# A change to a kernel

A Trainium2 kernel in raw Bass. Each change is traced through the code before it is run; then its result is given, and at the end why.

## The inputs

From the reference program:

~~~python
kernel_name = 'mk_decoder_preln_d2_seqx_r8_73dbb5'
~~~

The reference program's inputs, by name, type and shape:

~~~text
x: float32 [16, 56, 256]
ctx_2048: float32 [16, 1500, 256]
mask_BxSx4224_bf0: bool [16, 56, 528]
L0_attn_W_qkv: float32 [8192, 256]
L0_attn_W_z: float32 [4096, 256]
L0_attn_W_b: float32 [32, 256]
L0_attn_W_a: float32 [32, 256]
L0_attn_conv_w: float32 [8192, 4]
L0_attn_dt_bias: float32 [32]
L0_attn_A_log: float32 [32]
L0_attn_norm_w: float32 [128]
L0_attn_W_out: float32 [256, 4096]
L0_xattn_wq: float32 [256, 256]
L0_xattn_wk: float32 [256, 256]
L0_xattn_wv: float32 [256, 256]
L0_xattn_wo: float32 [256, 256]
L0_ffn_gate_w: float32 [8, 256]
L0_ffn_w1: float32 [8, 512, 256]
L0_ffn_w2: float32 [8, 256, 512]
L0_ffn_w3: float32 [8, 512, 256]
L1_attn_Wq: float32 [256, 256]
L1_attn_bq: float32 [256]
L1_attn_Wk: float32 [128, 256]
L1_attn_bk: float32 [128]
L1_attn_Wv: float32 [128, 256]
L1_attn_bv: float32 [128]
L1_attn_Wo: float32 [256, 256]
L1_attn_bo: float32 [256]
L1_attn_rand_matrix: float32 [8, 16]
L1_xattn_Wq: float32 [256, 2048]
L1_xattn_Wk: float32 [256, 512]
L1_xattn_Wv: float32 [256, 512]
L1_xattn_Wo: float32 [2048, 256]
L1_xattn_q_norm_w: float32 [128]
L1_xattn_k_norm_w: float32 [128]
L1_ffn_W_r: float32 [8, 256]
L1_ffn_b_r: float32 [8]
L1_ffn_W1: float32 [1024, 256]
L1_ffn_b1: float32 [1024]
L1_ffn_W2: float32 [256, 1024]
L1_ffn_b2: float32 [256]
L1_ffn_A1: float32 [8, 8, 256]
L1_ffn_B1: float32 [8, 1024, 8]
L1_ffn_A2: float32 [8, 8, 1024]
L1_ffn_B2: float32 [8, 256, 8]
~~~

## The kernel

This version passes the check below. Parts that the changes do not touch are left out, as marked.

~~~python
from collections import namedtuple
from contextlib import ExitStack
import numpy as np
import concourse.bass as bass
from concourse import mybir
F32 = mybir.dt.float32
F32R = mybir.dt.float32r
ALU = mybir.AluOpType
ACT = mybir.ActivationFunctionType
AX = mybir.AxisListType
BATCH, SEQ, HID = 16, 56, 256
PAIRS = BATCH // 2
PT = 2 * SEQ
TOK = BATCH * SEQ
HALF = TOK // 2
# ... lines 16 to 19 left out
NK, DK, NV, KC = 16, 128, 32, 4
# ... lines 21 to 24 left out
SYS = PAIRS * GV
UNITS = PAIRS * GV // 4
BLK = SEQ // 2
# ... lines 28 to 36 left out
AH, AHKV, AD = 16, 8, 16
AF = AD // 2
QKH = AH + AHKV
# ... lines 40 to 44 left out
def sb(nc, ctx, name, shape, dt=F32):
    return ctx.enter_context(nc.sbuf_tensor(f"{name}_sb", list(shape), dt))
# ... lines 47 to 52 left out
def sems(nc, ctx, tag, names, pairs="", slots=""):
# ... lines 54 to 58 left out
def load_constants(nc, k, t):
    with ExitStack() as ctx:
# ... lines 61 to 68 left out
        def _(pool):
            nc.gpsimd.memset(k.ones[:], 1.0).then_inc(s.filled, 1)
            nc.gpsimd.memset(k.minus_half[:], -0.5).then_inc(s.filled, 1)
            nc.gpsimd.memset(k.half[:], 0.5).then_inc(s.filled, 1)
# ... lines 73 to 82 left out
def layernorm(nc, k, tag, loads, early=(), keep=None):
    with ExitStack() as ctx:
# ... lines 85 to 93 left out
        def _(sp):
            for dst, src in loads:
                sp.dma_start(dst, src).then_inc(s.loaded, 16)
            for dst, src, landed in early:
                sp.dma_start(dst, src).then_inc(landed, 16)
            sp.wait_ge(s.loaded, 16 * len(loads))
        @block.vector
        def _(dve):
# ... lines 102 to 112 left out
            for b in (1, 3):
                dve.wait_ge(s.turned, b + 1)
                nc.vector.tensor_copy(k.xnT[:, b % CC, (b // CC) * HALF:(b // CC + 1) * HALF],
                                      ps[:, b, 0:HALF]).then_inc(s.copied, 1)
# ... lines 117 to 131 left out
        def _(act):
            for b in (0, 2):
                act.wait_ge(s.turned, b + 1)
                nc.scalar.copy(k.xnT[:, b % CC, (b // CC) * HALF:(b // CC + 1) * HALF],
                               ps[:, b, 0:HALF]).then_inc(s.copied, 1)
# ... lines 137 to 139 left out
def gdn_gates(nc, k, t, gdn):
    with ExitStack() as ctx:
# ... lines 142 to 156 left out
        s = sems(nc, ctx, "gg", "product expb onep a_ready absa expa lna rate dt_ready done")
        block = ctx.enter_context(nc.Block())
        psv = ps[0:PT, 0, :].rearrange("q (p n) -> q p n", p=PAIRS)
        @block.tensor
        def _(pe):
            for p in range(PAIRS):
                for c in range(CC):
                    last = nc.tensor.matmul(psv[:, p, :], k.xnT[:, c, p * PT:(p + 1) * PT], wba[:, c, :],
                                            start=(c == 0), stop=(c == CC - 1))
            last.then_inc(s.product, 1)
        @block.scalar
        def _(act):
            act.wait_ge(s.product, 1)
            nc.scalar.activation(exp_b[:], psv[:, :, 0:NV], ACT.Exp, scale=-1.0).then_inc(s.expb, 1)
            nc.scalar.activation(rate[:], rows[:, NV:2 * NV], ACT.Exp).then_inc(s.rate, 1)
            act.wait_ge(s.absa, 1)
            nc.scalar.activation(exp_a[:], absa[:], ACT.Exp, scale=-1.0).then_inc(s.expa, 1)
            act.wait_ge(s.expa, 1)
            nc.scalar.activation(ln_a[:], exp_a[:], ACT.Ln, bias=1.0).then_inc(s.lna, 1)
        @block.vector
        def _(dve):
            dve.wait_ge(s.expb, 1)
            nc.vector.tensor_tensor(a[:], psv[:, :, NV:2 * NV],
                                    rows[:, 0:NV].unsqueeze(1).broadcast_to([PT, PAIRS, NV]), ALU.add)\
                .then_inc(s.a_ready, 1)
            dve.wait_ge(s.a_ready, 1)
            nc.vector.scalar_tensor_tensor(out=absa[:], in0=a[:], scalar=-1.0, in1=a[:],
                                           op0=ALU.mult, op1=ALU.max).then_inc(s.absa, 1)
            dve.wait_ge(s.expb, 1)
            nc.vector.tensor_scalar_add(onep[:], exp_b[:], 1.0).then_inc(s.onep, 1)
            dve.wait_ge(s.onep, 1)
            nc.vector.reciprocal(k.beta[:], onep[:]).then_inc(s.done, 1)
            dve.wait_ge(s.lna, 1)
            nc.vector.scalar_tensor_tensor(out=dt[:], in0=a[:], scalar=0.0, in1=ln_a[:],
                                           op0=ALU.max, op1=ALU.add).then_inc(s.dt_ready, 1)
            dve.wait_ge(s.dt_ready, 1)
            dve.wait_ge(s.rate, 1)
            nc.vector.scalar_tensor_tensor(out=k.logdecay[:], in0=dt[:], scalar=-1.0,
                                           in1=rate[:].unsqueeze(1).broadcast_to([PT, PAIRS, NV]),
                                           op0=ALU.mult, op1=ALU.mult).then_inc(s.done, 1)
            dve.wait_ge(s.done, 2)
def gdn_project(nc, k, t, grp, s, ctx):
# ... lines 199 to 205 stand in the diff
    nk = sb(nc, ctx, "gp_nk", [PT, PAIRS])
    proj = pb(nc, ctx, "gp_proj", 4)
    psk = pb(nc, ctx, "gp_psk", 2)
    psv = pb(nc, ctx, "gp_psv", 2)
    block = ctx.enter_context(nc.Block())
# ... lines 211 to 216 stand in the diff
    @block.sync
    def _(sp):
        for h in range(1, GK):
            if h >= 2:
                sp.wait_ge(s.conv_done, 4 * (grp * GK + h - 1))
            sp.dma_start(w[h % 2][:], t["gdn_w"][grp * GK + h]).then_inc(s.w_in[h % 2], 16)
    @block.tensor
    def _(pe):
# ... lines 225 to 234 stand in the diff
            pe.wait_ge(s.squared, 2 * n + which + 1)
            pe.wait_ge(s.v_done, 4 * n)
            for p in range(PAIRS):
                last = nc.tensor.matmul(psv[0:PT, 1, which * PAIRS + p:which * PAIRS + p + 1],
                                        sq[:, which, p * PT:(p + 1) * PT], k.ones[:, 0:1],
                                        start=True, stop=True)
            if which == 1:
                last.then_inc(s.ssq, 1)
        def products(h, n, quads):
            for gp in quads:
                pe.wait_ge(s.gm_done, 4 * n + (gp - 1 if gp >= 2 else 0))
                for e in range(2):
                    p = 2 * gp + e
                    last = nc.tensor.matmul(psk[0:PT, gp % 2, e * 2 * PT:(e + 1) * 2 * PT],
                                            conv[:, h % 2, 0, p * PT:(p + 1) * PT],
                                            conv[:, h % 2, 0:2, p * PT:(p + 1) * PT], start=True, stop=True)
                last.then_inc(s.kq_done, 1)
        def turn_values(h, n, tiles):
            for q in tiles:
                pe.wait_ge(s.conv_done, 4 * n + 3 + q // 2)
                if q == 1:
                    pe.wait_ge(s.nsq_ready, n + 1)
                pe.wait_ge(s.v_done, 4 * n + (q - 1 if q >= 2 else 0))
                for e in range(HPAIRS):
                    p = (q % 2) * HPAIRS + e
                    last = nc.tensor.transpose(psv[0:PT, q % 2, e * 128:(e + 1) * 128],
                                               conv[:, h % 2, 2 + q // 2, p * PT:(p + 1) * PT], k.ident[:])
                last.then_inc(s.v_turned[h % 2], 1)
        for new, old, n in heads():
            for part in range(4):
                for e in range(2):
                    if new is not None:
                        project(new, n, 2 * part + e)
                    if old is not None and part == 0:
                        norms(old, n - 1, e)
                if old is not None:
                    if part < 2:
                        products(old, n - 1, (2 * part, 2 * part + 1))
                    else:
                        turn_values(old, n - 1, (2 * part - 4, 2 * part - 3))
    @block.scalar
    def _(act):
        for h in range(GK):
            n = grp * GK + h
            if h >= 2:
                act.wait_ge(s.kq_done, 4 * (n - 1))
# ... lines 281 to 306 stand in the diff
            dve.wait_ge(s.roots, 2 * n)
            nc.vector.tensor_scalar_max(nsq[:], psv[0:PT, 1, 0:2 * PAIRS].rearrange("q (w p) -> q w p", w=2),
                                        1e-24).then_inc(s.nsq_ready, 1)
            dve.wait_ge(s.nsq_ready, n + 1)
            nc.vector.reciprocal(k.rnk2[:, h, :], nsq[:, 0, :]).then_inc(s.rnk2, 1)
        def mask(h, n, quads):
            for gp in quads:
                dve.wait_ge(s.kq_done, 4 * n + gp + 1)
                nc.vector.tensor_tensor(k.gmtt[:, h * PAIRS * 2 * PT:(h + 1) * PAIRS * 2 * PT]
                                        .rearrange("q (p w) -> q p w", p=PAIRS)[:, 2 * gp:2 * gp + 2, :],
                                        psk[0:PT, gp % 2, 0:4 * PT].rearrange("q (e w) -> q e w", e=2),
                                        k.kqmask[:].unsqueeze(1).broadcast_to([PT, 2, 2 * PT]),
                                        ALU.mult).then_inc(s.gm_done, 1)
        def values(h, n, tiles):
            dve.wait_ge(s.roots, 2 * n + 2)
            for q in tiles:
                dve.wait_ge(s.v_turned[h % 2], 4 * (grp * 2 + h // 2) + q + 1)
                nc.vector.tensor_tensor(k.v[:, h * VPK + q // 2, (q % 2) * HPAIRS:(q % 2 + 1) * HPAIRS, :],
# ... lines 325 to 332 stand in the diff
                    if part == 0:
                        norms(old, n - 1)
                    if part < 2:
                        mask(old, n - 1, (2 * part, 2 * part + 1))
                    else:
                        values(old, n - 1, (2 * part - 4, 2 * part - 3))
                if new is not None:
                    convolve(new, n, part)
    @block.gpsimd
    def _(pool):
        for new, old, n in heads():
            if old is not None:
                pool.wait_ge(s.nsq_ready, n)
                pool.wait_ge(s.v_done, 4 * (n - 1))
                nc.gpsimd.tensor_tensor(nk[:], nsq[:, 0, :], k.half[0:PT, 0:PAIRS], ALU.pow).then_inc(s.roots, 1)
                nc.gpsimd.tensor_tensor(k.rnq[:, old, :], nsq[:, 1, :], k.minus_half[0:PT, 0:PAIRS],
                                        ALU.pow).then_inc(s.roots, 1)
            if new is not None:
                pool.wait_ge(s.ssq, n)
                for which in range(2):
                    pool.wait_ge(s.conv_done, 4 * n + which + 1)
                    nc.gpsimd.tensor_tensor(sq[:, which, :], conv[:, new % 2, which, :], conv[:, new % 2, which, :],
                                            ALU.mult).then_inc(s.squared, 1)
class ContextValues:
    SLOTS = 3
    def __init__(self, nc, k, t, s, ctx, tag, ps, first, tiles_before):
        self.nc, self.k, self.t, self.s, self.ps = nc, k, t, s, ps
        self.first, self.first_piece, self.before = *first, tiles_before
        self.w = sb(nc, ctx, f"{tag}_wv", [128, CC, XKV * XD])
        self.raw = sb(nc, ctx, f"{tag}_vraw", [128, self.SLOTS, CC, 256])
        self.stage = sb(nc, ctx, f"{tag}_vstage", [128, 2, XKV * XD])
    def load_weights(self, sp):
        sp.dma_start(self.w[:], self.t["x_wv"]).then_inc(self.s.v_w, 16)
    def load(self, act, y):
        if y >= self.SLOTS:
            act.wait_ge(self.s.v_ps, self.before + 2 * (y - self.SLOTS + 1))
        act.dma_start(self.raw[:, y % self.SLOTS], self.t["c_pieces"][self.first_piece + y]).then_inc(self.s.v_raw[y % self.SLOTS], 16)
    def product(self, pe, x, uses_before):
        y = x // 2
        slot = y % self.SLOTS
        if x % 2 == 0:
            pe.wait_ge(self.s.v_raw[slot], uses_before * 16 + 16 * (y // self.SLOTS + 1))
        if x >= 2:
            pe.wait_ge(self.s.v_staged, self.before + x - 1)
        for c in range(CC):
            last = self.nc.tensor.matmul(self.ps[:, x % 2, :], self.raw[:, slot, c, x % 2 * KT:x % 2 * KT + 128],
                                         self.w[:, c, :], start=(c == 0), stop=(c == CC - 1))
        last.then_inc(self.s.v_ps, 1)
    def evict(self, act, x, tiles):
# ... lines 382 to 384 left out
        self.nc.scalar.copy(self.stage[:, x % 2, :], self.ps[:, x % 2, :]).then_inc(self.s.v_staged, 1)
# ... lines 386 to 393 left out
def gdn_systems_and_solve(nc, k, t, grp, s, ctx):
# ... lines 395 to 398 left out
    prod = sb(nc, ctx, "gv_prod", [2 * SYS, 2, BLK, BLK])
# ... lines 400 to 412 left out
    def return_systems(eng, half):
        eng.wait_ge(s.t_out[half], 16 * (grp + 1))
        eng.wait_ge(s.zeroed, grp + 1)
        for b in range(2):
            r0 = half * SEQ + b * BLK
            eng.dma_start(k.tt[r0:r0 + BLK, :, r0:r0 + BLK],
                          k.scratch_t[half, b].rearrange("m r c -> r m c")).then_inc(s.t_in, 16)
    @block.sync
    def _(sp):
# ... lines 422 to 424 left out
        for part in range(4):
# ... lines 426 to 428 left out
            for half in range(2):
                for b in range(2):
                    r0 = half * SEQ + b * BLK
                    sp.dma_start(k.scratch_a[half, b, m].rearrange("m r c -> r m c"),
                                 k.apt[r0:r0 + BLK, 0, m, r0:r0 + BLK]).then_inc(s.a_out, 16)
        sp.wait_ge(s.a_out, 256 * (grp + 1))
        for half in range(2):
            sp.dma_start(flat(asys[half * SYS:(half + 1) * SYS]),
                         k.scratch_a[half].rearrange("b m r c -> m b (r c)")).then_inc(s.a_in, 16)
        sp.wait_ge(s.z, upto(PAIRS - 1))
        sp.dma_start(wz, t["gdn_wz"][grp][:, :, 512:1024]).then_inc(s.wz_in, 16)
        sp.wait_ge(s.solved, (BLK - 1) * (grp + 1))
        for half in range(2):
            sp.dma_start(k.scratch_t[half].rearrange("b m r c -> m b (r c)"),
                         flat(tsys[half * SYS:(half + 1) * SYS])).then_inc(s.t_out[half], 16)
        return_systems(sp, 0)
    @block.gpsimd
    def _(pool):
# ... lines 447 to 452 left out
        nc.gpsimd.memset(tsys[:], 0.0).then_inc(s.t_zero, 1)
        pool.wait_ge(s.t_zero, 2 * grp + 1)
# ... lines 455 to 457 left out
        nc.gpsimd.tensor_tensor(flat(tsys[:])[:, :, 0:BLK * BLK:BLK + 1], ones, ones, ALU.mult).then_inc(s.t_zero, 1)
        nc.gpsimd.memset(k.gmtt[:], 0.0).then_inc(s.zeroed, 1)
        made.finish(pool, TILES)
        pool.wait_ge(s.t_in, 64 * (grp + 1))
    @block.tensor
    def _(pe):
# ... lines 464 to 472 left out
        for q in range(2):
            pe.wait_ge(s.wz_in, 32 * grp + 16 * (q + 1))
            for p in range(PAIRS):
# ... lines 476 to 478 left out
                for c in range(CC):
                    last = nc.tensor.matmul(ps[0:PT, u % 2, :], k.xnT[:, c, p * PT:(p + 1) * PT], wz[:, c, :],
# ... lines 481 to 485 left out
    def _(act):
        for y in range(made.SLOTS):
            made.load(act, y)
        act.wait_ge(s.lead, 3 * grp + 2)
# ... lines 490 to 505 left out
    def _(dve):
        nc.vector.memset(dec[0][:, :, 0:1], 1.0).then_inc(s.lead, 1)
        nc.vector.memset(dec[1][:, :, 0:1], 1.0).then_inc(s.lead, 1)
        nc.vector.tensor_tensor(cs[:].rearrange("q p (h e) -> q p h e", e=VPK),
                                k.beta[:, :, bass.ds(grp * GV, GV)].rearrange("q p (h e) -> q p h e", e=VPK),
                                k.rnk2[:].rearrange("q h p -> q p h").unsqueeze(3)
                                .broadcast_to([PT, PAIRS, GK, VPK]), ALU.mult).then_inc(s.lead, 1)
        with dve.Fori(0, PAIRS) as p:
            for j in range(2):
                dve.wait_ge(s.lead, 3 * grp + 3)
# ... lines 516 to 526 left out
        dve.wait_ge(s.a_in, 32 * (grp + 1))
        nc.vector.tensor_copy(aturn, asys[:].rearrange("m b j c -> m b c j")).then_inc(s.a_turned, 1)
        dve.wait_ge(s.t_zero, 2 * grp + 2)
        dve.wait_ge(s.a_turned, grp + 1)
        for c in range(1, BLK):
            if c > 1:
                dve.wait_ge(s.solved, (BLK - 1) * grp + c - 1)
            nc.vector.tensor_tensor(prod[:, :, 0:c, 0:c], tsys[:, :, 0:c, 0:c],
                                    aturn[:, :, c, 0:c].unsqueeze(2).broadcast_to([2 * SYS, 2, c, c]),
                                    ALU.mult).then_inc(s.prod, 1)
            dve.wait_ge(s.prod, (BLK - 1) * grp + c)
            nc.vector.tensor_reduce(tsys[:, :, 0:c, c], prod[:, :, 0:c, 0:c], AX.X, ALU.add)\
                .then_inc(s.solved, 1)
def gdn_output(nc, k, t, grp, s, ctx):
# ... lines 541 to 557 left out
    Y, R, W, O, T, OUT = (0, 1), (2, 3), 4, 5, 6, 7
# ... lines 559 to 633 left out
    def _(act):
        for i in range(UNITS + 6):
            u = i
            if u < UNITS:
# ... lines 638 to 640 left out
                nc.scalar.copy(y[:, u % 3, :], ps[0:PT, Y[u % 2], :]).then_inc(s.y_ready, 1)
# ... lines 642 to 646 left out
            if u == 0:
                act.wait_ge(s.wo_in, 16 * grp + 16)
                nc.scalar.mul(wo[:], wo[:], k.normw[:]).then_inc(s.wo_scaled, 1)
            u = i - 5
            if 0 <= u < UNITS:
# ... lines 652 to 654 left out
                nc.scalar.copy(ogT[:, u % 2, :], ps[:, T, 0:4 * PT]).then_inc(s.ogT, 1)
# ... lines 656 to 682 left out
                nc.vector.tensor_tensor(w[:], ps[0:PT, W, :], y[:, u % 3, :], ALU.add).then_inc(s.w_ready, 1)
            u = i - 3
            if 0 <= u < UNITS:
                dve.wait_ge(s.osq, upto(u))
                dve.wait_ge(s.mean, upto(u - 1))
                nc.vector.tensor_reduce(ssq[:], quad(osq[:]), AX.X, ALU.add).then_inc(s.ssq_o, 1)
                dve.wait_ge(s.ogn, upto(u - 1))
                nc.vector.tensor_tensor(og[:], ps[0:PT, O, :], k.gate[:, u, :], ALU.mult).then_inc(s.og, 1)
            u = i - 6
            if 0 <= u < UNITS and u % 2:
                p = u // 2
                dve.wait_ge(s.out, upto(u))
                nc.vector.tensor_tensor(k.x[:, p, :], k.x[:, p, :], ps[0:PT, OUT, 0:HID], ALU.add)\
                    .then_inc(s.added, 1)
    @block.gpsimd
    def _(pool):
        pool.wait_ge(s.rq, 2 * grp + 2)
        for i in range(UNITS + 6):
            u = i - 3
            if 0 <= u < UNITS:
                p, q, m = unit(u)
                pool.wait_ge(s.ssq_o, upto(u))
                nc.gpsimd.tensor_tensor(mean[:], ssq[:], rq2[:, p, q * 4:q * 4 + 4], ALU.mult).then_inc(s.mean, 1)
                pool.wait_ge(s.mean, upto(u))
                nc.gpsimd.tensor_tensor(eps[:], mean[:], k.eps6[0:PT, 0:4], ALU.add).then_inc(s.eps, 1)
                pool.wait_ge(s.eps, upto(u))
                nc.gpsimd.tensor_tensor(root[:], eps[:], k.minus_half[0:PT, 0:4], ALU.pow).then_inc(s.root, 1)
                pool.wait_ge(s.root, upto(u))
                nc.gpsimd.tensor_tensor(fac[:], root[:], rq[:, p, q * 4:q * 4 + 4], ALU.mult).then_inc(s.fac, 1)
                pool.wait_ge(s.fac, upto(u))
                pool.wait_ge(s.og, upto(u))
                pool.wait_ge(s.turned, upto(u - 1))
                nc.gpsimd.tensor_tensor(quad(ogn[:]), quad(og[:]), fac[:].unsqueeze(2).broadcast_to([PT, 4, 128]),
                                        ALU.mult).then_inc(s.ogn, 1)
        pool.wait_ge(s.w_in[0], 32 * grp + 48)
def gated_delta_rule(nc, k, t):
    with ExitStack() as ctx:
        k.beta = sb(nc, ctx, "beta", [PT, PAIRS, NV])
        k.logdecay = sb(nc, ctx, "logdecay", [PT, PAIRS, NV])
        k.after = sb(nc, ctx, "after", [PT, PT])
        k.upto = sb(nc, ctx, "upto", [PT, PT])
        k.kqmask = sb(nc, ctx, "kqmask", [PT, 2 * PT])
# ... lines 725 to 731 stand in the diff
        k.v = sb(nc, ctx, "values", [PT, GV, PAIRS, 128])
        k.gmtt = sb(nc, ctx, "gmtt", [PT, GK * PAIRS * 2 * PT])
        k.tt = k.gmtt[:].rearrange("q (m w) -> q m w", w=PT)
        k.apt = sb(nc, ctx, "apt", [PT, 2, SYS, PT])
        k.rnk2 = sb(nc, ctx, "rnk2", [PT, GK, PAIRS])
        k.rnq = sb(nc, ctx, "rnq", [PT, GK, PAIRS])
        k.scratch_a = nc.dram_tensor("scratch_a", [2, 2, SYS, BLK, BLK], F32, kind="Internal").ap()
        k.scratch_t = nc.dram_tensor("scratch_t", [2, 2, SYS, BLK, BLK], F32, kind="Internal").ap()
        with nc.Fori(0, GROUPS) as grp:
            with ExitStack() as inner:
                gdn_project(nc, k, t, grp, s, inner)
            with ExitStack() as both:
                k.gate = sb(nc, both, "gates", [PT, UNITS, 512])
                for part in (gdn_systems_and_solve, gdn_output):
                    with ExitStack() as inner:
                        part(nc, k, t, grp, s, inner)
def context_loads(k, t, p):
    for e in range(2):
        yield k.kvT[:, p % 2, e], t["c_ctxT"][2 * p + e][:, :, 0:CTX], k.ca.t_in[p % 2]
    for e in range(2):
        yield k.kv[:, p % 2, e], t["c_ctx"][2 * p + e], k.ca.n_in[p % 2]
def context_projections(nc, k, t):
    with ExitStack() as ctx:
        wq = sb(nc, ctx, "cp_wq", [128, CC, HID])
        wk = sb(nc, ctx, "cp_wk", [128, CC, HID])
        wv = sb(nc, ctx, "cp_wv", [128, CC, HID])
        layernorm(nc, k, "ln1", [(wq[:], t["c_wq"]), (wk[:], t["c_wk"]), (wv[:], t["c_wv"]), (k.wo[:], t["c_wo"])],
                  early=[load for p in range(2) for load in context_loads(k, t, p)])
        ps = pb(nc, ctx, "cp_ps", 8)
        s = sems(nc, ctx, "cp", "product even odd padded")
        block = ctx.enter_context(nc.Block())
        @block.gpsimd
        def _(pool):
            nc.gpsimd.memset(k.qP[:, :, :, SEQ:], 0.0).then_inc(s.padded, 1)
            pool.wait_ge(s.padded, 1)
        @block.tensor
        def _(pe):
            for n in range(16):
                if n >= 8:
                    pe.wait_ge((s.even, s.odd)[n % 2], (n - 8) // 2 + 1)
                if n < 8:
                    w, f, half = (wq, wk)[n // 4], n // 2 % 2, n % 2
                    for c in range(CC):
                        last = nc.tensor.matmul(ps[:, n, 0:HALF], w[:, c, f * 128:(f + 1) * 128],
                                                k.xnT[:, c, half * HALF:(half + 1) * HALF],
                                                start=(c == 0), stop=(c == CC - 1))
                else:
                    for e in range(2):
                        b = 2 * (n - 8) + e
                        for c in range(CC):
                            last = nc.tensor.matmul(ps[0:SEQ, n % 8, e * HID:(e + 1) * HID],
                                                    k.xnT[:, c, b * SEQ:(b + 1) * SEQ], wv[:, c, :],
                                                    start=(c == 0), stop=(c == CC - 1))
                last.then_inc(s.product, 1)
        def evacuate(eng, n, copy, scaled):
            eng.wait_ge(s.product, n + 1)
            done = (s.even, s.odd)[n % 2]
            if n < 4:
                f, half = n // 2, n % 2
                scaled(k.qP[:, f, half * PAIRS:(half + 1) * PAIRS, 0:SEQ],
                       ps[:, n, 0:HALF].rearrange("d (b n) -> d b n", n=SEQ), 1 / 16).then_inc(done, 1)
            elif n < 8:
                copy(k.knT[:, n // 2 % 2, n % 2 * HALF:(n % 2 + 1) * HALF], ps[:, n, 0:HALF]).then_inc(done, 1)
            else:
                copy(k.vnew[:, 2 * (n - 8):2 * (n - 8) + 2, :].rearrange("q b d -> q (b d)"),
                     ps[0:SEQ, n % 8, :]).then_inc(done, 1)
        @block.scalar
        def _(act):
            for n in range(0, 16, 2):
                evacuate(act, n, nc.scalar.copy, nc.scalar.mul)
# ... lines 802 to 805 left out
def context_softmax(nc, k, t):
    KEYS = CTX + SEQ
# ... lines 808 to 811 left out
    with ExitStack() as ctx:
# ... lines 813 to 829 left out
        def _(sp):
            for p in range(2, PAIRS):
                loads = list(context_loads(k, t, p))
                sp.wait_ge(s.scored, p - 1)
                for dst, src, landed in loads[0:2]:
                    sp.dma_start(dst, src).then_inc(landed, 16)
                sp.wait_ge(s.pv, p - 1)
                for dst, src, landed in loads[2:4]:
                    sp.dma_start(dst, src).then_inc(landed, 16)
        @block.tensor
        def _(pe):
            def scores(p, spans):
                if 0 in spans:
                    pe.wait_ge(k.ca.t_in[p % 2], 32 * (p // 2) + 32)
# ... lines 844 to 850 left out
                if 3 in spans:
                    for c in range(CC):
                        for e in range(2):
                            b = 2 * p + e
                            last = nc.tensor.matmul(ps_s[e * 64:(e + 1) * 64, 3, SPAN - SEQ:SPAN], k.qP[:, c, b, :],
                                                    k.knT[:, c, b * SEQ:(b + 1) * SEQ],
                                                    start=(c == 0), stop=(c == CC - 1))
                    last.then_inc(s.scored, 1)
            def turn_probs(p, rounds):
                for r in rounds:
# ... lines 861 to 863 left out
                    for i in range(r * QT, min(r * QT + QT, NT)):
                        n = KT if i < NKT else SEQ
# ... lines 866 to 868 left out
            def values(p):
# ... lines 870 to 873 left out
                for i in range(NT):
                    for e in range(2):
                        n = KT if i < NKT else SEQ
# ... lines 877 to 908 left out
        def copy_probs(eng, copy, p, r, copied):
            tiles = range(r * QT, min(r * QT + QT, NT))
            n = KT if tiles[0] < NKT else SEQ
            eng.wait_ge(s.turned, 4 * p + r + 1)
            copy(pT[0:n, tiles[0]:tiles[-1] + 1, :].rearrange("q i n -> q (i n)"),
                 ps_t[0:n, r % 2, 0:len(tiles) * 128]).then_inc(copied, 1)
        @block.scalar
        def _(act):
            for i in range(PAIRS + 1):
                new, old, older = present(i)
                if old is not None:
                    for r in (0, 2):
                        copy_probs(act, nc.scalar.copy, old, r, s.act_copied)
# ... lines 922 to 929 left out
        def _(dve):
            for i in range(PAIRS + 2):
# ... lines 932 to 934 left out
                if older is not None:
                    dve.wait_ge(s.o_turned, older + 1)
                    nc.vector.tensor_copy(oT[:].rearrange("d c (e n) -> d c e n", e=2),
                                          ps_x[:, 0, 0:HID].rearrange("d (c e n) -> d c e n", c=CC, e=2)[:, :, :, 0:SEQ])\
# ... lines 939 to 978 left out
def context_attention(nc, k, t):
    with ExitStack() as ctx:
        k.qP = sb(nc, ctx, "ca_qP", [128, CC, BATCH, 64])
        k.knT = sb(nc, ctx, "ca_knT", [128, CC, TOK])
        k.vnew = sb(nc, ctx, "ca_vnew", [SEQ, BATCH, HID])
# ... lines 984 to 986 left out
        k.ca = sems(nc, ctx, "ca", "", pairs="t_in n_in")
        context_projections(nc, k, t)
        context_softmax(nc, k, t)
def route(nc, k, tag, norm_tag, weight, bias, experts=8, loads=(), awaited=None,
          pool_work=None, act_work=None, keep=None):
    N = PAIRS * experts
    with ExitStack() as ctx:
        w = sb(nc, ctx, f"{tag}_w", [128, CC, experts])
        earlier = sb(nc, ctx, f"{tag}_earlier", [PT, experts * experts])
# ... lines 996 to 1005 left out
        before = sb(nc, ctx, f"{tag}_before", [PT, N, experts])
# ... lines 1007 to 1017 left out
        def _(sp):
            for dst, src, loaded in loads:
                sp.dma_start(dst, src).then_inc(loaded, 16)
# ... lines 1021 to 1025 left out
        def _(pe):
            for p in range(PAIRS):
                for c in range(CC):
                    last = nc.tensor.matmul(ps[0:PT, 0, p * experts:(p + 1) * experts],
                                            k.xnT[:, c, p * PT:(p + 1) * PT], w[:, c, :],
# ... lines 1031 to 1039 left out
        def _(dve):
# ... lines 1041 to 1047 left out
            raw = ps[0:PT, 0, 0:N].rearrange("q (p e) -> q p e", p=PAIRS)
            if bias is None:
                step(nc.vector.tensor_copy(logit[:], raw))
            else:
                step(nc.vector.tensor_tensor(logit[:], raw, brow[:].unsqueeze(1)
# ... lines 1053 to 1076 left out
def routed_experts(nc, k, t, s, plan):
# ... lines 1078 to 1082 left out
    with ExitStack() as ctx:
# ... lines 1084 to 1087 left out
        before = sb(nc, ctx, "es_before", [128, E0, E0])
# ... lines 1089 to 1189 left out
        def _(act):
# ... lines 1191 to 1194 left out
            for n in range(ETILES + 1):
# ... lines 1196 to 1202 left out
                if 0 <= i < ETILES:
# ... lines 1204 to 1206 left out
                    nc.scalar.copy(res[:, i % 3, :], down[:, i % 2, 0:HID]).then_inc(s.evicted, 1)
# ... lines 1208 to 1317 left out
def routed_swiglu(nc, k, t):
    with ExitStack() as ctx:
# ... lines 1320 to 1334 left out
        def second_copy(act):
            nc.scalar.copy(k.xn[:, 1, :, 0:HID], k.xn[:, 0, :, 0:HID]).then_inc(s.copied, 1)
            act.wait_ge(s.plan_in, 16)
            nc.scalar.copy(k.xn[:, :, :, HID], ids).then_inc(s.copied, 1)
# ... lines 1339 to 1343 left out
def feature_products(nc, k, t):
# ... lines 1345 to 1350 left out
    with ExitStack() as ctx:
# ... lines 1352 to 1369 left out
        layernorm(nc, k, "ln3", [(dst[:], t[name]) for dst, name in (
# ... lines 1371 to 1377 left out
        def _(sp):
            for dst, name in ((k.wo, "f_wo"), (k.bo, "f_bo")):
                sp.dma_start(dst[:], t[name]).then_inc(s.loaded, 16)
# ... lines 1381 to 1383 left out
        def _(pe):
            for p in range(PAIRS):
                for c in range(CC):
                    last = nc.tensor.matmul(ps[0:PT, p, :], k.xnT[:, c, p * PT:(p + 1) * PT], w[:, c, :],
# ... lines 1388 to 1414 left out
        def _(act):
# ... lines 1416 to 1421 left out
            for p in range(PAIRS):
# ... lines 1423 to 1425 left out
                nc.scalar.copy(rotT[:, p % 2, :], ps[:, p % 2, 0:3 * PT]).then_inc(s.copied, 1)
# ... lines 1427 to 1430 left out
        def _(dve):
# ... lines 1432 to 1458 left out
            for p in range(PAIRS):
                dve.wait_ge(s.feat, p + 1)
                prod = ps[0:PT, 4 + p % 4, 0:QKH * AF].rearrange("q (h f) -> q h f", f=AF)
                at = arg[:, p * QKH:(p + 1) * QKH, :]
                nc.vector.tensor_copy(at[:, :, 0:AF], prod).then_inc(s.argued, 1)
                nc.vector.tensor_scalar_add(at[:, :, AF:], prod, float(np.pi / 2)).then_inc(s.argued, 1)
# ... lines 1465 to 1472 left out
def feature_mix(nc, k, t):
    QN, KN = AH * AD, AHKV * AD
    with ExitStack() as ctx:
        prod = sb(nc, ctx, "fm_prod", [PT, 2, AH, AHKV, AD])
# ... lines 1477 to 1483 left out
        TILES = BATCH * NKT - FIRST
        made = ContextValues(nc, k, t, k.fv, ctx, "fm", ps_v, (FIRST, FIRST // 2), PRODUCT_TILES)
        s = sems(nc, ctx, "fm", "prod scored prod2 mixed out back turned copied")
        block = ctx.enter_context(nc.Block())
        @block.gpsimd
        def _(pool):
            for p in range(PAIRS):
# ... lines 1491 to 1493 left out
                nc.gpsimd.tensor_tensor(prod[:, p % 2], feat[:, 0:AH, :].unsqueeze(2)
                                        .broadcast_to([PT, AH, AHKV, AD]),
                                        feat[:, AH:, :].unsqueeze(1).broadcast_to([PT, AH, AHKV, AD]),
                                        ALU.mult).then_inc(s.prod, 1)
        @block.vector
        def _(dve):
            for p in range(PAIRS):
                dve.wait_ge(s.prod, p + 1)
                nc.vector.tensor_reduce(score[:, p % 2], prod[:, p % 2], AX.X, ALU.add).then_inc(s.scored, 1)
# ... lines 1503 to 1510 left out
        def _(sp):
            made.load_weights(sp)
            for p in range(PAIRS):
                sp.wait_ge(s.mixed, p + 1)
                for e in range(2):
                    sp.dma_start(k.scratch_f[2 * p + e].rearrange("h t d -> t h d"),
                                 mixed[e * SEQ:(e + 1) * SEQ, p]).then_inc(s.out, 16)
            sp.wait_ge(s.out, 16 * BATCH)
            flat = k.scratch_f.rearrange("b h t d -> (b h t d)").rearrange("(p q n) -> q p n", q=PT, n=HID)
            sp.dma_start(again[:], flat).then_inc(s.back, 16)
        @block.tensor
        def _(pe):
# ... lines 1523 to 1525 left out
            pe.wait_ge(s.back, 16)
# ... lines 1527 to 1533 left out
        def _(act):
# ... lines 1535 to 1539 left out
            for b in range(4):
                act.wait_ge(s.turned, b + 1)
                nc.scalar.mul(k.oT[:, b % CC, (b // CC) * HALF:(b // CC + 1) * HALF], ps[:, b, 0:HALF],
                              2.0 / AD).then_inc(s.copied, 1)
def feature_attention(nc, k, t):
    with ExitStack() as ctx:
# ... lines 1546 to 1550 left out
        k.scratch_f = nc.dram_tensor("scratch_f", [BATCH, AH, SEQ, AD], F32, kind="Internal").ap()
# ... lines 1552 to 1555 left out
def split_piece(nc, k, pool, pre, n, slot):
    pool.wait_ge(pre.raw_in, 16 * n + 16)
    nc.gpsimd.tensor_tensor(k.piece[:, slot, 0], k.raw[:], k.ones[:, 0:1].unsqueeze(2)
                            .broadcast_to([128, CC, KS]), ALU.mult).then_inc(pre.split, 1)
    pool.wait_ge(pre.split, 2 * n + 1)
    nc.gpsimd.tensor_tensor(k.piece[:, slot, 1], k.raw[:], k.piece[:, slot, 0], ALU.subtract)\
        .then_inc(pre.split, 1)
def grouped_queries(nc, k, t, pre):
    QUADS = PAIRS * XKV
    with ExitStack() as ctx:
# ... lines 1566 to 1574 left out
        qT = sb(nc, ctx, "gq_qT", [128, 2, 2, XH, SEQ])
# ... lines 1576 to 1583 left out
        def _(sp):
            sp.dma_start(k.raw[:], t["x_ctxT"][0]).then_inc(pre.raw_in, 16)
            sp.dma_start(wraw[:], t["x_wk"]).then_inc(pre.w_in, 16)
            sp.wait_ge(pre.split, 2)
            sp.dma_start(k.raw[:], t["x_ctxT"][1]).then_inc(pre.raw_in, 16)
# ... lines 1589 to 1594 left out
        def _(pe):
            for u in range(QUADS + 2):
                if u < QUADS:
# ... lines 1598 to 1600 left out
                    for c in range(CC):
                        last = nc.tensor.matmul(ps[0:PT, u % 4, :], k.xnT[:, c, p * PT:(p + 1) * PT],
# ... lines 1603 to 1614 left out
        def _(act):
            act.wait_ge(s.weight, 1)
            for u in range(QUADS + 2):
                if u == QUADS // 4:
                    act.wait_ge(pre.w_in, 16)
                    nc.scalar.copy(k.wk_split[:, 0], wraw[:]).then_inc(pre.w_high, 1)
# ... lines 1621 to 1626 left out
                if v >= 0:
# ... lines 1628 to 1631 left out
                    nc.scalar.mul(qT[:, p % 2, :, g * 4:(g + 1) * 4, :].rearrange("d j h n -> d h j n"),
# ... lines 1633 to 1667 left out
def grouped_softmax(nc, k, t, pre):
# ... lines 1669 to 1675 left out
    with ExitStack() as ctx:
# ... lines 1677 to 1681 left out
        qraw = sb(nc, ctx, "gx_qraw", [128, XH, SEQ])
        qhalf = sb(nc, ctx, "gx_qhalf", [128, 2, 2, XH, SEQ], F32R)
# ... lines 1684 to 1762 left out
        def pairs(eng, task):
            def run(i, tasks, lacking=LACKING):
                before = [TURNS // 2 * i + (NKT // 2 - x) for x in lacking]
                for kind, e, n, bank, uses in tasks:
                    if isinstance(uses, tuple):
                        uses = [before[b] + uses[b] for b in range(2)]
                    elif uses is not None:
                        uses = before[bank] + uses
                    task(i, kind, e, n, bank, uses)
# ... lines 1772 to 1785 left out
        def _(sp):
            def load(n):
                sp.wait_ge(pre.split, 2 * n)
                sp.dma_start(k.raw[:], t["x_ctxT"][n]).then_inc(pre.raw_in, 16)
# ... lines 1790 to 1824 left out
        def _(pe):
# ... lines 1826 to 1836 left out
            def turn_keys(tile, count, bank, use):
                pe.wait_ge(s.k_normed, count + 1)
                pe.wait_ge(copied[bank], use)
                for g in range(XKV):
                    last = nc.tensor.transpose(ps_t[:, bank, g * KT:(g + 1) * KT],
                                               kn[:, tile % 2, g * 128:(g + 1) * 128], k.ident[0:KT, 0:KT])
                last.then_inc(turned[bank], 1)
            def task(i, kind, e, n, bank, use):
# ... lines 1845 to 1858 left out
                elif kind == "turn_keys":
                    slot, count = key_tile(i, e, n)
                    turn_keys(n, count, bank, use)
# ... lines 1862 to 1865 left out
                elif kind == "turn_probs":
                    if n == 0:
                        pe.wait_ge(s.probn, step + 1)
                    pe.wait_ge(copied[bank], use)
                    for x in range(QT):
                        last = nc.tensor.transpose(ps_t[0:KT, bank, x * PT:(x + 1) * PT],
                                                   prob[:, e % 2, (n * QT + x) * KT:(n * QT + x + 1) * KT],
                                                   k.ident[0:PT, 0:PT])
                    last.then_inc(turned[bank], 1)
                elif kind in ("early_values", "late_values"):
# ... lines 1876 to 1881 left out
                    pe.wait_ge(copied[bank], use[bank] - 1 if early else use[bank])
                    pe.wait_ge(copied[1 - bank], use[1 - bank])
# ... lines 1884 to 1901 left out
        def copy_keys(eng, copy, slot, tile, bank, use):
            eng.wait_ge(turned[bank], use + 1)
            copy(kT[:, slot, :, tile * KT:(tile + 1) * KT],
                 ps_t[:, bank, 0:XKV * KT].rearrange("d (g n) -> d g n", g=XKV)).then_inc(copied[bank], 1)
        def copy_probs(eng, copy, e, r, bank, use):
            eng.wait_ge(turned[bank], use + 1)
            copy(pT[:, r * QT:(r + 1) * QT, e % 2, :], ps_t[0:KT, bank, 0:QT * PT].rearrange("q (x n) -> q x n", n=PT))\
                .then_inc(copied[bank], 1)
        @block.scalar
        def _(act):
# ... lines 1912 to 1916 left out
            def task(i, kind, e, n, bank, use):
# ... lines 1918 to 1928 left out
                elif kind == "turn_keys":
                    copy_keys(act, nc.scalar.copy, key_tile(i, e, n)[0], n, bank, use)
                elif kind == "turn_probs" and not dve_copies(n):
                    copy_probs(act, nc.scalar.copy, e, n, bank, use)
                elif kind == "late_values":
# ... lines 1934 to 1936 left out
                    nc.scalar.copy(oT[:, 2 * h:2 * h + 4, j * SEQ:(j + 1) * SEQ],
                                   ps_o[:, 0, 0:2 * PT].rearrange("d (h n) -> d h n", h=4)).then_inc(s.stored, 1)
            def high_keys(slot, count, group, step, copies):
# ... lines 1940 to 1944 left out
                nc.scalar.copy(khalf[:, group % 2, 0], kT[:, slot, group]).then_inc(s.k_high, 1)
            for tile in range(NKT):
                square(tile, tile, tile < 2)
                if tile and (tile - 1) % 2 == 0:
                    copy_keys(act, nc.scalar.copy, 0, tile - 1, 0, (tile - 1) // 2)
# ... lines 1950 to 1952 left out
        def _(pool):
# ... lines 1954 to 1957 left out
            def task(i, kind, e, n, bank, use):
# ... lines 1959 to 1974 left out
            def halve_queries(batch, slot, used):
# ... lines 1976 to 1978 left out
                nc.gpsimd.tensor_tensor(qhalf[:, slot, 0], qraw[:], k.ones[:, 0:1].unsqueeze(2)
                                        .broadcast_to([128, XH, SEQ]), ALU.mult).then_inc(s.q_high, 1)
# ... lines 1981 to 1991 left out
        def _(dve):
# ... lines 1993 to 2003 left out
            def task(i, kind, e, n, bank, use):
# ... lines 2005 to 2020 left out
                elif kind == "turn_probs" and dve_copies(n):
                    copy_probs(dve, nc.vector.tensor_copy, e, n, bank, use)
# ... lines 2023 to 2033 left out
def grouped_attention(nc, k, t):
    k.scratch_q = nc.dram_tensor("scratch_q", [PAIRS, 128, 2, XH, SEQ], F32, kind="Internal").ap()
    with ExitStack() as ctx:
        k.wk_split = sb(nc, ctx, "ga_wk", [128, 2, CC, XKV * XD], F32R)
        k.raw = sb(nc, ctx, "ga_raw", [128, CC, KS])
# ... lines 2039 to 2042 left out
def lora_slots(nc, k, a1):
    ER = E1 * R1
    with ExitStack() as ctx:
# ... lines 2046 to 2049 left out
        s = sems(nc, ctx, "ls", "product onehot chosen weight scaled zeroed masked turned copied low summed")
# ... lines 2051 to 2053 left out
        def _(pool):
            nc.gpsimd.memset(z[:], 0.0).then_inc(s.zeroed, 1)
        @block.tensor
        def _(pe):
            for p in range(PAIRS):
                for c in range(CC):
                    last = nc.tensor.matmul(psv[:, p, :], k.xnT[:, c, p * PT:(p + 1) * PT], a1[:, c, :],
                                            start=(c == 0), stop=(c == CC - 1))
            last.then_inc(s.product, 1)
            for m in range(2):
                for half in range(2):
                    pe.wait_ge(s.masked, 2 * PAIRS + 1 if m else PAIRS)
                    for e in range(HPAIRS):
                        last = nc.tensor.transpose(pt[:, 2 * m + half, e * PT:(e + 1) * PT],
                                                   z[:, m, half * HPAIRS + e, :], k.ident[0:PT, 0:PT])
                    last.then_inc(s.turned, 1)
        @block.scalar
        def _(act):
            for n in range(4):
                act.wait_ge(s.turned, n + 1)
                nc.scalar.copy(k.zs[:, 0, n // 2, (n % 2) * HALF:(n % 2 + 1) * HALF], pt[:, n, 0:HALF])\
                    .then_inc(s.copied, 1)
        @block.vector
        def _(dve):
# ... lines 2078 to 2087 left out
            dve.wait_ge(s.zeroed, 1)
# ... lines 2089 to 2097 left out
            for n in range(4):
                dve.wait_ge(s.copied, n + 1)
                cols = slice((n % 2) * HALF, (n % 2 + 1) * HALF)
                nc.vector.tensor_tensor(k.zs[:, 1, n // 2, cols], pt[:, n, 0:HALF], k.zs[:, 0, n // 2, cols],
                                        ALU.subtract).then_inc(s.low, 1)
def lora_mlp(nc, k, w1s, b1xs, b1, w2a2, b2x, b2):
    FT = F1 // 128
    ER = E1 * R1
    with ExitStack() as ctx:
# ... lines 2107 to 2113 left out
        s = sems(nc, ctx, "lm", "upped differed based changed first_gelued gelued downed weighed parted zeroed summed turned copied last added")
        block = ctx.enter_context(nc.Block())
        N = 2 * FT
        base = sb(nc, ctx, "lm_base", [128, 2, HALF])
        both = sb(nc, ctx, "lm_both", [128, 2, HALF])
        @block.gpsimd
        def _(pool):
            nc.gpsimd.memset(z2[:], 0.0).then_inc(s.zeroed, 1)
        @block.tensor
        def _(pe):
            for n in range(N):
                f, half = n // 2, n % 2
                cols = slice(half * HALF, (half + 1) * HALF)
# ... lines 2127 to 2131 left out
                for x, (weight, values) in enumerate(terms):
                    last = nc.tensor.matmul(up[:, n % 2, 0:HALF], weight, values, start=(x == 0),
# ... lines 2134 to 2137 left out
                for x, (a, b) in enumerate(SPLIT_TERMS):
                    last = nc.tensor.matmul(up[:, 2 + n % 2, 0:HALF], b1xs[:, a, f * 128:(f + 1) * 128],
# ... lines 2140 to 2151 left out
            for half in range(2):
                pe.wait_ge(s.summed, (half + 1) * HPAIRS)
                for e in range(HPAIRS):
                    last = nc.tensor.transpose(pt[:, half, e * PT:(e + 1) * PT], z2[:, half * HPAIRS + e, :],
# ... lines 2156 to 2164 left out
        def _(act):
            for n in range(N + 1):
                if n < N:
                    f, half = n // 2, n % 2
                    act.wait_ge(s.based, n + 1)
                    nc.scalar.activation(hT[:, 0, f, half * HALF:(half + 1) * HALF], base[:, n % 2],
                                         ACT.Gelu_apprx_tanh, bias=b1[:, f:f + 1]).then_inc(s.first_gelued, 1)
                if n:
                    f, half = (n - 1) // 2, (n - 1) % 2
                    act.wait_ge(s.changed, n)
                    nc.scalar.activation(hT[:, 1, f, half * HALF:(half + 1) * HALF], both[:, (n - 1) % 2],
                                         ACT.Gelu_apprx_tanh, bias=b1[:, f:f + 1]).then_inc(s.gelued, 1)
            for half in range(2):
                act.wait_ge(s.turned, half + 1)
                nc.scalar.copy(z2T[:, half * HALF:(half + 1) * HALF], pt[:, half, 0:HALF]).then_inc(s.copied, 1)
        @block.vector
        def _(dve):
# ... lines 2182 to 2184 left out
            for n in range(N):
# ... lines 2186 to 2188 left out
                nc.vector.tensor_copy(base[:, n % 2], up[:, n % 2, 0:HALF]).then_inc(s.based, 1)
# ... lines 2190 to 2193 left out
                nc.vector.tensor_tensor(both[:, n % 2], up[:, 2 + n % 2, 0:HALF], base[:, n % 2], ALU.add)\
                    .then_inc(s.changed, 1)
            dve.wait_ge(s.zeroed, 1)
# ... lines 2197 to 2217 left out
def routed_lora(nc, k, t):
    with ExitStack() as ctx:
# ... lines 2220 to 2241 left out
        to_split = ((k.xs, k.xnT), (w1s, w1), (b1xs, b1x))
        def high_parts(act):
            for parts, src in to_split:
                if src is w1:
                    act.wait_ge(s.loaded, 16 * len(operands))
                nc.scalar.copy(parts[:, 0], src[:]).then_inc(s.high, 1)
        def low_parts(pool):
            for n, (parts, src) in enumerate(to_split):
                pool.wait_ge(s.high, n + 1)
                nc.gpsimd.tensor_tensor(parts[:, 1], src[:], parts[:, 0], ALU.subtract).then_inc(s.low, 1)
            pool.wait_ge(s.low, len(to_split))
        route(nc, k, "r1", "ln5", t["r1_w"], t["r1_b"], loads=[(dst[:], t[name], s.loaded) for dst, name in operands],
# ... lines 2254 to 2257 left out
def decoder(nc, t, out, stages=range(6)):
    with ExitStack() as ctx:
        k = Shared()
        k.x = sb(nc, ctx, "x", [PT, PAIRS, HID])
        k.xnT = sb(nc, ctx, "xnT", [128, CC, TOK])
# ... lines 2263 to 2266 left out
        k.half = sb(nc, ctx, "half", [128, 8])
        k.values_hbm = nc.dram_tensor("values_hbm", [BATCH * NKT, 128, XKV * XD], F32, kind="Internal").ap()
# ... lines 2269 to 2274 left out
def lay_out(**inputs):
# ... lines 2276 to 2298 left out
    same = (r // SEQ) == (c // SEQ)
# ... lines 2300 to 2303 left out
    ctxT = np.zeros((BATCH, 128, CC, CTX + 6), np.float32)
    ctxT[..., 0:CTX] = a["ctx_2048"].reshape(BATCH, CTX, CC, 128).transpose(0, 3, 2, 1)
    o["c_ctxT"] = ctxT
    o["c_pieces"] = f(np.stack([ctxT[:, :, :, y * 2 * KT:y * 2 * KT + 256] for y in range(NKT // 2)], axis=1)
                      .reshape(BATCH * NKT // 2, 128, CC, 256))
    nat = np.zeros((BATCH, 128, NKT, HID), np.float32)
    nat[:, 0:KT] = a["ctx_2048"].reshape(BATCH, NKT, KT, HID).transpose(0, 2, 1, 3)
# ... lines 2311 to 2318 left out
    after = np.zeros((128, 128))
# ... lines 2320 to 2333 left out
    ang = np.arange(SEQ, dtype=np.float32)[:, None] * inv[None, :]
# ... lines 2335 to 2347 left out
    o["x_ctxT"] = f(a["ctx_2048"].reshape(BATCH * NKS, KS, CC, 128).transpose(0, 3, 2, 1))
# ... lines 2349 to 2359 left out
def kernel(**inputs):
# ... lines 2361 to 2369 left out
    return r.results[0]["out"].reshape(BATCH, SEQ, HID)
~~~

## The check

Each version is built for the chip and then run in the instruction-level simulator with its race detector on. The run must end, and the outputs must be finite and agree with the reference within bounds. A version can fail by a data race, a semaphore race, a deadlock, NaN or inf, wrong values, a read of memory that it has not written, or a refusal by the build. The simulator fills memory that was never written with NaN and refuses most reads of bytes that still belong to an earlier tile.

## Change 1, to the kernel above

~~~diff
--- before.py
+++ after.py
@@ -199,7 +199,6 @@
     W = 4 * CC * 128 + 4 * KC
     other = sb(nc, ctx, "gp_w", [128, W])
     w = (k.shared, other)
-    raw = sb(nc, ctx, "gp_raw", [128, 4, BATCH, KC - 1 + SEQ])
     conv = sb(nc, ctx, "gp_conv", [128, 2, 4, TOK])
     sq = sb(nc, ctx, "gp_sq", [128, 2, TOK])
     nsq = sb(nc, ctx, "gp_nsq", [PT, 2, PAIRS])
@@ -211,6 +210,7 @@
     wt = [w[j][:, 0:4 * CC * 128].rearrange("c (i k n) -> c i k n", i=4, k=CC) for j in range(2)]
     wc = [w[j][:, 4 * CC * 128:].rearrange("c (i k) -> c i k", i=4) for j in range(2)]
     STEPS = 4 * (KC - 2)
+    by_seq = lambda bank: bank.rearrange("c (b t) -> c b t", t=64)[:, :, 0:SEQ]
     def heads():
         for h in range(GK + 1):
             yield (h if h < GK else None), (h - 1 if h else None), grp * GK + h
@@ -225,10 +225,12 @@
         def project(h, n, q):
             if q == 0:
                 pe.wait_ge(s.w_in[h % 2], 16 * (grp * 2 + h // 2) + 16)
-            pe.wait_ge(s.evac, 8 * n + (q - 3 if q >= 4 else 0))
+            if q % 2 == 0:
+                pe.wait_ge(s.conv_done, 4 * n + (q // 2 - 1 if h or q >= 4 else 0))
             for c in range(CC):
-                last = nc.tensor.matmul(proj[:, q % 4, 0:HALF], wt[h % 2][:, q // 2, c, :],
-                                        k.xnT[:, c, (q % 2) * HALF:(q % 2 + 1) * HALF],
+                last = nc.tensor.matmul(by_seq(proj[:, q % 4, :]), wt[h % 2][:, q // 2, c, :],
+                                        k.xnT[:, c, (q % 2) * HALF:(q % 2 + 1) * HALF]
+                                        .rearrange("c (b t) -> c b t", t=SEQ),
                                         start=(c == 0), stop=(c == CC - 1))
             last.then_inc(s.projected, 1)
         def norms(h, n, which):
@@ -281,26 +283,24 @@
             for q in range(8):
                 tile, half = q // 2, q % 2
                 act.wait_ge(s.projected, 8 * n + q + 1)
-                if h:
-                    act.wait_ge(s.conv_done, 4 * (n - 1) + tile + 1)
                 if q == 4 and h >= 2:
                     act.wait_ge(s.v_turned[h % 2], 4 * (grp * 2 + h // 2))
-                src = proj[:, q % 4, 0:HALF]
-                nc.scalar.copy(raw[:, tile, half * PAIRS:(half + 1) * PAIRS, KC - 1:],
-                               src.rearrange("c (b t) -> c b t", t=SEQ))
-                nc.scalar.mul(conv[:, h % 2, tile, half * HALF:(half + 1) * HALF], src,
+                nc.scalar.mul(conv[:, h % 2, tile, half * HALF:(half + 1) * HALF]
+                              .rearrange("c (b t) -> c b t", t=SEQ), by_seq(proj[:, q % 4, :]),
                               wc[h % 2][:, tile, KC - 1:KC]).then_inc(s.evac, 1)
     @block.vector
     def _(dve):
         def convolve(h, n, tile):
             dve.wait_ge(s.evac, 8 * n + 2 * tile + 2)
             dst = conv[:, h % 2, tile, :].rearrange("c (b t) -> c b t", t=SEQ)
+            raw = proj[:, tile % 2 * 2:tile % 2 * 2 + 2, :].rearrange("c e (b t) -> c (e b) t", t=64)
             for tap in range(KC - 1):
                 if tap:
                     dve.wait_ge(s.conv_step, STEPS * n + 2 * tile + tap)
                 done = s.conv_done if tap == KC - 2 else s.conv_step
-                nc.vector.scalar_tensor_tensor(out=dst, in0=raw[:, tile, :, tap:tap + SEQ],
-                                               scalar=wc[h % 2][:, tile, tap:tap + 1], in1=dst,
+                back = KC - 1 - tap
+                nc.vector.scalar_tensor_tensor(out=dst[:, :, back:], in0=raw[:, :, 0:SEQ - back],
+                                               scalar=wc[h % 2][:, tile, tap:tap + 1], in1=dst[:, :, back:],
                                                op0=ALU.mult, op1=ALU.add).then_inc(done, 1)
         def norms(h, n):
             dve.wait_ge(s.ssq, n + 1)
@@ -325,8 +325,6 @@
                                         psv[0:PT, q % 2, :].rearrange("q (p d) -> q p d", p=HPAIRS),
                                         nk[:, (q % 2) * HPAIRS:(q % 2 + 1) * HPAIRS].unsqueeze(2)
                                         .broadcast_to([PT, HPAIRS, 128]), ALU.mult).then_inc(s.v_done, 1)
-        nc.vector.memset(raw[:, :, :, 0:KC - 1], 0.0).then_inc(s.padded, 1)
-        dve.wait_ge(s.padded, grp + 1)
         for new, old, n in heads():
             for part in range(4):
                 if old is not None:
@@ -725,7 +723,7 @@
         k.normw = sb(nc, ctx, "normw", [128, 1])
         k.shared = sb(nc, ctx, "shared", [128, 4 * CC * 128 + 4 * KC])
         s = sems(nc, ctx, "gdn", "evac projected squared v_done ssq gm_done kq_done conv_done nsq_ready "
-                 "conv_step padded roots rnk2 lead a_out a_in a_turned solved t_in t_zero zeroed prod "
+                 "conv_step roots rnk2 lead a_out a_in a_turned solved t_in t_zero zeroed prod "
                  "wz_in wo_in v_w v_ps v_staged silu z y_ready d_ready y r r_ready w w_ready o og osq ogn ogT turned out added "
                  "wo_scaled ssq_o mean eps root fac rq", pairs="w_in v_turned emm u_ready dec_ready apt v_out t_out", slots="v_raw")
         gdn_gates(nc, k, t, s)
~~~

### Trace

1. The hunks in order.
 - Hunk 1 drops the SBUF buffer `raw` [128, 4, 16, 59] of `gdn_project`.
 - Hunk 2 adds the lambda `by_seq`, which views one bank as [128, 8, 56] with row pitch 64.
 - Hunk 3 (PE) replaces the per-q `s.evac` wait with a `s.conv_done` wait at even q, writes the strided bank view, and reshapes the `k.xnT` operand to 8 by 56.
 - Hunk 4 (ACT) drops the `conv_done` wait and the copy into `raw`. The `mul` reads the strided bank.
 - Hunk 5 (DVE) lets `convolve` read PSUM `proj`, two banks per instruction, and shortens each tap's range by `back`.
 - Hunk 6 drops the pad memset and the `padded` wait.
 - Hunk 7 drops the `padded` semaphore name.

2. Names left behind. Do `raw` or `s.padded` survive in this function? The remaining `raw` is the local of `convolve`, set from `proj[:, tile % 2 * 2:tile % 2 * 2 + 2, :]` before use. The only printed `padded` increment and wait of the `gdn` set went together in hunk 6. The `padded` of `context_projections` belongs to its own `cp` set. `by_seq` is defined before the engine functions. All bodies of `gdn_project` are printed, so nothing is orphaned.

3. Geometry of the matmul output. A bank is 512 fp32. `ps[0:PT, 0, :]` split by 8 into 2*NV = 64 columns elsewhere agrees with 512 per bank. With t=64, b is 8; row b starts at column 64b, and the last written column is 7*64+55 = 503. One matmul stays in one bank, with 448 outputs. The moving operand is columns (q%2)*448 onward, as 8 by 56, in the same order. The Trainium skill's PSUM page says a strided output sets bits only on the columns it addresses and that `first_mm` clears the bank's bits. Each bank holds one open group (c=0 starts, c=1 stops), so c=1 adds on exactly the columns that c=0 wrote.

4. Are gap columns 56..63 ever read? ACT reads `by_seq(...)`, columns 0..55 of each row. DVE reads `raw[:, :, 0:SEQ - back]`: 53, 54, 55 columns for taps 0, 1, 2. No gap column is touched, so no unwritten PSUM is read.

5. Legality of the DVE operand. For even tiles banks 0 and 1 are viewed as "c (e b) t": e steps 512, b steps 64 with count 8, so they merge to one dim of 16 with step 64. The pattern is [128, 16, 53]; dst is [128, 16, 53] as well. Only in0 is in PSUM; in1 and the scalar are in SBUF, which respects the one-PSUM-input rule. Reading several PSUM banks with one instruction is stated as allowed on trn2. ACT's `mul` now has matching 3-D shapes [128, 8, 56] on both sides.

6. Arithmetic. The old padded row put position 0 at index 3, so output t took x[t+tap-3] with weight tap. Now back = 3-tap, and dst[t] for t >= back takes x[t-back]. Tap 0: dst[3:] += w0*x[0:53]. Tap 2: dst[1:] += w2*x[0:55]. Omitted positions formerly added a zero. Sequence order in (e b) is bank 0 for batches 0..7 and bank 1 for 8..15, matching `half` in ACT. Tap order and the initial w3 product are unchanged.

7. DVE chain on dst. STEPS = 8. For tile 1 of head n, tap 1 waits `conv_step` 8n+3 and tap 2 waits 8n+4; taps 0 and 1 of each tile increment it, two per tile. Tap 2 increments `conv_done`. Each in-place read follows a completed write. The first tap waits `evac` 8n+2*tile+2, so both ACT halves have landed.

8. Reuse of the banks by PE. Tile T of head n is the (4n+T)th tile, and the prior user of its banks is two tiles earlier, finished when `conv_done` reaches 4n+T-1.
 - h=0: q=0 and q=2 wait 4n, q=4 waits 4n+1, q=6 waits 4n+2.
 - h=1: q=0 waits 4n-1, q=2 waits 4n, q=4 waits 4n+1, q=6 waits 4n+2.
 - h=3 uses the same formula.
 
 Odd q has no wait of its own, but the even q before it covers both banks of the pair on the same in-order queue. Since that tile's DVE taps waited for both its evacuations, `conv_done` also covers ACT's reads, so dropping the PE's `evac` wait loses nothing.

9. Bank collisions. Could ACT and DVE read one bank at once, which the PSUM page says also raises `PSUM_COLLISION`? DVE on banks 0 and 1 begins only after both `evac` counts of that tile. ACT's next read of bank 0 needs `projected` of tile T+2, whose matmul waited for `conv_done` of T. Meanwhile PE and ACT work on banks 2 and 3; within a pair ACT reads bank 2 only after its matmul and PE is then on bank 3. No two engines share a bank.

10. The removed ACT wait `conv_done` 4(n-1)+tile+1. Did it also guard `conv[:, h % 2]`? Head h overwrites the slot of h-2. Its tiles 0 and 1 are read by `products`, covered by `kq_done` 4*(n-1), and by Pool's squares. PE's `norms` waits both `squared` values before `products` on the same queue, so `kq_done` implies those squares finished. Tiles 2 and 3 are read by `turn_values`, covered by `v_turned[h % 2]` at q == 4. The DVE taps of head h-2 finished before the PE project whose `projected` ACT awaits. All readers stay ordered.

11. The weights. `sp` reloads `w[h % 2]` after `conv_done` 4*(grp*GK+h-1), which is all of head h-2. That count still implies ACT's read of `wc` and PE's read of `wt`, through `evac` and `projected`.

12. Deadlock, since PE now depends on DVE two tiles back. In head n, part 0, PE needs 4n-1: DVE's `convolve` in part 2 of the previous iteration. DVE there first needed `values` 0 and 1, whose transposes PE issued in that same part 2. In part 1 PE needs 4n: the previous part 3, after `values` 2 and 3, whose transposes PE issued before leaving that iteration. In part 2 PE needs 4n+1, from DVE's part 0. DVE first does `norms` (PE's `norms` of part 0) and `mask` 0 and 1 (products of part 0), all earlier on PE. In part 3 PE needs 4n+2, after masks 2 and 3 of part 1, likewise earlier. ACT's `kq_done` and `v_turned` targets come from the previous PE iteration. Pool needs `ssq` n and `conv_done` 4n+1 and 4n+2, which this order supplies. In the final iteration there is no new head and no project. No cycle appears.

13. Semaphore counting. `conv_done` is raised only by DVE tap 2 and `evac` only by ACT, each in order on its queue, monotone over 16 heads. At grp 0, h 0 the wait target is 0, never negative. SBUF use shrinks by `raw`.

14. Weighing. No fault was found. The riskiest new access is DVE's two-bank read of `proj` against PE's overwrite two tiles later. It is closed by `pe.wait_ge(s.conv_done, 4 * n + (q // 2 - 1 if h or q >= 4 else 0))`, with ACT excluded by the `evac` wait. The remaining risk is an unseen builder check on the strided matmul output. The forecast is that the version passes.

Verdict before the run: it passes the check (chance of passing: 92 in 100).

### Result

The version passed the check. It also gave the right result on a Trainium2 chip.

## Why change 1 passed

A near version failed with a data race:

~~~text
PsumBankConflict: PSUM bank conflict (core 0): PE WRITE(gp_proj) and the earlier Activation READ(gp_proj) both use PSUM bank 0, partitions 0-31, and nothing orders them: the earlier instruction is Activation instruction #11 and engine PE is only synchronized with Activation instructions through #10.
Prior Instruction I-792 : ACT Activation wait:S[gdn_projected]>=R[Activation_tmp_789] out=[dt.float32@gp_conv_sb_set+1792:[[7168, 128], [1, 448]]] in=[dt.float32@gp_proj_set:[[2048, 128], [64, 8], [1, 56]], 0, dt.float32@shared_sb_set+1035:[[1040, 128], [1, 1]], 0] func=ActivationFunctionType.Identity  update:S[gdn_evac]++1
[cut]
~~~

From that version to this one:

~~~diff
--- before.py
+++ after.py
@@ -227,5 +227,5 @@
                 pe.wait_ge(s.w_in[h % 2], 16 * (grp * 2 + h // 2) + 16)
             if q % 2 == 0:
-                pe.wait_ge(s.conv_done, 4 * n + (q // 2 - 1 if q >= 4 else q // 2 - 2 if h else 0))
+                pe.wait_ge(s.conv_done, 4 * n + (q // 2 - 1 if h or q >= 4 else 0))
             for c in range(CC):
                 last = nc.tensor.matmul(by_seq(proj[:, q % 4, :]), wt[h % 2][:, q // 2, c, :],
~~~

`convolve` now reads its taps from PSUM, so each `proj` bank pair stays in use until the last tap. The easiest place to break is PE's wait before overwriting a pair.

Tile T of head n is tile 4n+T and takes the banks of tile 4n+T-2. That tile is finished when `conv_done` reaches 4n+T-1. The line `pe.wait_ge(s.conv_done, 4 * n + (q // 2 - 1 if h or q >= 4 else 0))` asks for exactly that when h > 0. At h = 0 it asks for at least that. ACT is covered as well, because `convolve` first waits `s.evac` for both halves.

The near version used `q // 2 - 2` for q < 4 with h, one tile short. For head 1 at q=0 it waited for 2, so only tiles 0 and 1 of head 0 had to be done, while the banks belong to tile 2. The printed Activation fits: `gp_conv_sb_set+1792` is slot 0, tile 2, first half, `shared_sb_set+1035` is that tile's last weight, and the message names bank 0. The PE instruction is cut off; it is likely the q=0 matmul of the next head.

The rule comes from the message (nothing orders a PE write and an Activation read of one bank) and from the PSUM page on bank collisions.

The trace in hindsight. Step 8 decided it: its targets 4n-1, 4n, 4n+1 and 4n+2 for h=1 recount correctly, and so does its point that `conv_done` covers ACT's reads through `evac`. The near version's message shows what the first of these, one lower, lets through. No step's reasoning is false; only step 1's count is off, since the diff prints six hunks: its hunks 4 and 5 are one, so its hunks 6 and 7 are the fifth and sixth. Step 9's bank separation and step 12's cycle check agree with the printed loops. Step 14's open doubt, a builder check on the strided matmul output, is settled by the pass. Nothing rested on left-out lines of `gdn_project`, whose engine bodies are all printed.

To carry over. When a consumer is moved from an SBUF copy to the PSUM banks themselves, recount for each bank pair the semaphore value at which its last reader is done, and test the reuse wait at the first tiles of a later head, where one tile short is a bank conflict.
